# Cross-attention with residual and a top-two routed expert feed-forward

A Trainium2 kernel in raw Bass, and a series of changes to it. Each change is traced through the code, then its result is given.

Each engine runs its own `head`, then one `body` per batch, with the middle batches inside a hardware loop whose index is a register expression. Sync loads inputs, sends the three-part bfloat16 splits of queries and keys through DRAM into the stacked buffers `qst` and `kst`, and adds the row-maximum rows. Tensor makes projections, scores, values, transposes and router logits in PSUM; scalar evacuates and exponentiates; vector takes row maxima, normalises and adds residuals; gpsimd does splits, reciprocal roots and the low halves of weights and activations. Most buffers are single or doubled by batch parity, and counting semaphores such as `s_split`, `s_chunk` and `s_x2c` order writers and readers. After the batches, the expert feed-forward runs over four chunks of tokens and its sums go into `res`, which sync stores.

## The inputs

The reference program's inputs, by name, type and shape:

~~~text
x: float32 [8, 256, 128]
ctx_1024: float32 [8, 512, 128]
mask_BxSxS2_bf1: bool [8, 256, 512]
L0_xattn_Wq: float32 [128, 128]
L0_xattn_bq: float32 [128]
L0_xattn_Wk: float32 [128, 128]
L0_xattn_bk: float32 [128]
L0_xattn_Wv: float32 [128, 128]
L0_xattn_bv: float32 [128]
L0_xattn_Wo: float32 [128, 128]
L0_xattn_bo: float32 [128]
L0_ffn_router_w: float32 [128, 8]
L0_ffn_w1: float32 [8, 128, 256]
L0_ffn_w3: float32 [8, 128, 256]
L0_ffn_w2: float32 [8, 256, 128]
~~~

## The kernel

This version passes the check below. Parts that the changes do not touch are left out, as marked.

~~~python
from contextlib import ExitStack
import concourse.bass as bass
from concourse import mybir
ALU = mybir.AluOpType
ACT = mybir.ActivationFunctionType
AX = mybir.AxisListType
F32 = mybir.dt.float32
F32R = mybir.dt.float32r
BF16 = mybir.dt.bfloat16
I32 = mybir.dt.int32
U32 = mybir.dt.uint32
P = 128
def xattn_ffn_kernel(nc: bass.Bass, x, ctx_t, mask, wq_t, bq, wk_t, bk, wv_t, bv, wo_t, bo, router_w, w13, w2, out):
    B, S, D = x.shape
    S2 = ctx_t.shape[2]
    H, DH = 16, 8
    E = router_w.shape[1]
    WP, _, WN = w13.shape
    F = WN // 2
    NP = H // 2
    G = 2
    J = NP // G
    QT = S // P
    KC = S2 // P
    NT = B * QT
    FT = F // P
    PART = 3
    ROWS = 2 * 6 * DH
    KROWS = ROWS + 2 * PART
    CH = G * KC * J
    TILES = G * J * 2 * QT
    SHIFT = 14
    NST, NS, NPR = 3, 2, 8
    SCALE = float(DH) ** -0.5
    MASKED = 1.0e9 * float(DH) ** 0.5
    EPS = 1e-5
    TC = 4
    TT = NT // TC
    ROUTED = slice(0, NT - QT), slice(NT - QT, NT)
    LEAD = CH - 8
    assert CH == 32 and TILES == 32 and ROWS == 96 and QT * P * 2 == 512 and S2 == 512 and E == 8
    x_v = x.rearrange("b (t p) d -> p (b t) d", p=P)
    out_v = out.rearrange("b (t p) d -> p (b t) d", p=P)
    mask_v = mask.rearrange("b (t p) k -> p b t k", p=P)
    with ExitStack() as ctx:
        def sb(name, shape, dt):
            return ctx.enter_context(nc.sbuf_tensor(name, shape, dt))
        def pb(name, shape, dt):
            return ctx.enter_context(nc.psum_tensor(name, shape, dt))
        def sem(name):
            return ctx.enter_context(nc.semaphore(name))
# ... lines 52 to 63 left out
        bk_sb = sb("bk_sb", [P, 1], F32)
        bv_sb = sb("bv_sb", [P, 1], F32)
        bo_sb = sb("bo_sb", [P, D], F32)
        bvb = sb("bvb", [P, P], F32)
        obias = sb("obias", [P, D], F32)
        rw_sb = sb("rw_sb", [P, E], F32)
        ident = sb("ident", [P, P], F32)
        identb = sb("identb", [P, P], BF16)
        onesf = sb("onesf", [P, P], F32)
        stats = sb("stats", [P, 2, QT, 6], F32)
        mv = sb("mv", [P, 2, QT, 2], F32)
        vareps = sb("vareps", [P, 2, QT], F32)
        token = sb("token", [P, 32], F32)
        zero = sb("zero", [P, 1], F32)
        minus_half = sb("minus_half", [P, QT], F32)
        rstd = sb("rstd", [P, 2, QT], F32)
        xn = sb("xn", [P, QT, D], F32)
        xnT = sb("xnT", [P, S], F32)
        qf = [sb(f"qf{n}", [P, S], F32) for n in range(2)]
        kf = [sb(f"kf{n}", [P, S2], F32) for n in range(2)]
        qs = sb("qs", [P, PART, S], BF16)
        ks = sb("ks", [P, PART, S2], BF16)
        kst = [sb(f"kst{n}", [P, NP, S2], BF16) for n in range(2)]
        qst = [sb(f"qst{n}", [P, 2, NP, S], BF16) for n in range(2)]
        vx = [sb(f"vx{n}", [P, KC, NP, 2, 16], F32) for n in range(2)]
# ... lines 89 to 118 left out
        TERMS = ((0, 0, 3), (3, 0, 2), (5, 0, 1)), ((0, 0, 3), (3, 1, 2), (5, 2, 1))
        kd = nc.dram_tensor("k_stack", (6, 2 * DH, NP, S2), BF16, kind="Internal").ap()
        qd = nc.dram_tensor("q_stack", (2, 6, 2, DH, NP, S), BF16, kind="Internal").ap()
# ... lines 122 to 125 left out
        ps_b = pb("ps_b", [P, 512], F32)
        s_x = sem("s_x"); s_w = sem("s_w"); s_vo = sem("s_vo"); s_wf = [sem("s_wf0"), sem("s_wf1")]; s_wh = sem("s_wh"); s_wl = sem("s_wl"); s_w2 = sem("s_w2"); s_zero = sem("s_zero"); s_ctx = [sem("s_ctx0"), sem("s_ctx1")]; s_mask = [sem("s_mask0"), sem("s_mask1")]
        s_const = sem("s_const"); s_idz = sem("s_idz"); s_ones = sem("s_ones")
        s_bvb = sem("s_bvb"); s_obp = sem("s_obp"); s_ob = sem("s_ob"); s_resx = sem("s_resx")
        s_dve = sem("s_dve"); s_pool = sem("s_pool")
        s_mv1 = sem("s_mv1"); s_rs1 = sem("s_rs1"); s_mv2 = sem("s_mv2"); s_rs2 = sem("s_rs2")
        s_xn = sem("s_xn"); s_xnp = sem("s_xnp"); s_xnT = sem("s_xnT")
        s_qp = sem("s_qp"); s_qf = sem("s_qf"); s_kp = sem("s_kp"); s_kf = sem("s_kf")
        s_vp = sem("s_vp"); s_vx = sem("s_vx")
        s_split = sem("s_split"); s_dram = sem("s_dram"); s_stk = [sem("s_stk0"), sem("s_stk1")]
        s_mb = sem("s_mb"); s_mf = sem("s_mf"); s_flag = sem("s_flag")
        s_tile = sem("s_tile"); s_max = sem("s_max"); s_nsp = sem("s_nsp"); s_ntp = sem("s_ntp")
        s_nrow = sem("s_nrow"); s_nst = [sem("s_nst0"), sem("s_nst1")]
        s_chunk = sem("s_chunk"); s_exp = sem("s_exp"); s_pv = sem("s_pv"); s_raw = sem("s_raw")
        s_rt = sem("s_rt"); s_att = sem("s_att"); s_atp = sem("s_atp"); s_attT = sem("s_attT")
        s_op = sem("s_op"); s_res = sem("s_res"); s_xn2 = sem("s_xn2"); s_x2p = sem("s_x2p"); s_x2T = sem("s_x2T")
        s_x2h = sem("s_x2h"); s_x2c = sem("s_x2c"); s_lp = sem("s_lp"); s_lg = sem("s_lg")
        s_gap = sem("s_gap"); s_egap = sem("s_egap"); s_comb = sem("s_comb")
        s_g = sem("s_g"); s_u = sem("s_u"); s_act = sem("s_act"); s_hid = sem("s_hid"); s_eo = sem("s_eo")
        s_part = sem("s_part"); s_sum = sem("s_sum"); s_out = sem("s_out")
        tokens = []
        def carried(eng, s, value):
            eng.wait_ge(s, value)
            if not isinstance(value, int):
                tokens.append(0)
                cell = token[:, len(tokens) - 1:len(tokens)]
                if eng is nc.vector:
                    eng.memset(cell, 0.0)
                else:
                    eng.tensor_tensor(cell, zero[:, 0:1], zero[:, 0:1], ALU.add)
        class Chain:
            def __init__(self, s):
                self.s, self.base, self.n = s, 0, 0
            def mark(self, ins):
                self.n += 1
                ins.then_inc(self.s, 1)
            def settle(self, eng, wait=None):
                if wait is None:
                    eng.wait_ge(self.s, self.base + self.n)
                else:
                    wait(eng, self.s, self.base + self.n)
            def link(self, eng, ins):
                self.mark(ins)
                self.settle(eng)
        def batches(eng, head, body, chain=None, per_pair=0):
            head()
            body(0, 0)
            n0 = chain.n if chain else 0
            with eng.Fori(0, 2) as t:
                if chain:
                    chain.base, chain.n = n0 + t * per_pair, 0
# ... lines 177 to 184 left out
        def bank_of(c):
            return (c if c < SHIFT else c + 1) % NST, 2 if c in (SHIFT, SHIFT + 1) else 5 if c == SHIFT + 2 else 3
        def early(i, last):
            return not isinstance(i, int) or i < last
        def in_loop(i):
            return not isinstance(i, int) or 1 <= i < 5
        def later(i, first=1):
            return not isinstance(i, int) or i >= first
        block = ctx.enter_context(nc.Block())
        @block.sync
        def _(sp):
            def load_ctx(n, par):
                sp.dma_start(ctx_sb[par][:, :], ctx_t[n]).then_inc(s_ctx[par], 16)
            def load_mask(n, par):
                sp.dma_start(mask_sb[:, par], mask_v[:, n]).then_inc(s_mask[par], 16)
            def load_both(n, par):
                sp.wait_ge(s_mb, n - 1)
                sp.wait_ge(s_vp, n - 1)
                load_ctx(n, par)
                load_mask(n, par)
            def to_dram(n):
                if not isinstance(n, int) or n > 0:
                    for g in range(G):
                        sp.wait_ge(s_stk[g], 2 * 16 * n)
                sp.wait_ge(s_split, 6 * n + 3)
                for t, a, cnt in TERMS[1]:
                    for e in range(2):
                        sp.dma_start(qd[e, t:t + cnt, e].rearrange("t d p n -> (d p) t n"),
                                     qs[64 * e:64 * e + 64, a:a + cnt, :]).then_inc(s_dram, 16)
                sp.wait_ge(s_split, 6 * n + 6)
                for t, a, cnt in TERMS[0]:
                    sp.dma_start(kd[t:t + cnt].rearrange("t r p n -> (r p) t n"), ks[:, a:a + cnt, :]).then_inc(s_dram, 16)
                sp.wait_ge(s_dram, 16 * (9 * n + 11))
            def stack(n, g, par):
                if not isinstance(n, int) or n >= 2:
                    sp.wait_ge(s_chunk, CH * (n - 2) + CH // G * (g + 1))
                ps = slice(J * g, J * g + J)
                sp.dma_start(kst[par][0:ROWS, ps, :],
                             kd[:, :, ps].rearrange("t r p n -> (t r) p n")).then_inc(s_stk[g], 16)
                sp.dma_start(qst[par][0:ROWS, :, ps, :].rearrange("r e p n -> r e (p n)"),
                             qd[:, :, :, :, ps].rearrange("s t e d p n -> (t e d) s (p n)")).then_inc(s_stk[g], 16)
            def max_rows(n, g, par):
                sp.wait_ge(s_nrow, 2 * n + g + 1)
                for e in range(2):
                    r = PART * e
                    sp.dma_start(qst[par][ROWS + r:ROWS + r + PART, e, J * g:J * g + J, :],
                                 nrow[J * r:J * (r + PART), g, :]).then_inc(s_nst[g], 16)
            def head():
                sp.dma_start(x_sb[:, 0:QT, :], x_v[:, 0:QT, :]).then_inc(s_x, 16)
                sp.dma_start(wq_sb[:, :], wq_t).then_inc(s_w, 16)
                sp.dma_start(bq_sb[:, :], bq.rearrange("(p o) -> p o", o=1)).then_inc(s_w, 16)
                load_ctx(0, 0)
                sp.dma_start(wk_sb[:, :], wk_t).then_inc(s_w, 16)
                sp.dma_start(bk_sb[:, :], bk.rearrange("(p o) -> p o", o=1)).then_inc(s_w, 16)
                sp.wait_ge(s_zero, 1)
                for e in range(2):
                    sp.dma_start(qd[e, :, 1 - e].rearrange("t d p n -> t d (p n)"),
                                 qst[1][0:6 * DH, 0, :, :].rearrange("r p n -> r (p n)")).then_inc(s_dram, 16)
                load_mask(0, 0)
                sp.wait_ge(s_x, 16)
                sp.dma_start(x_sb[:, QT:NT, :], x_v[:, QT:NT, :]).then_inc(s_x, 16)
                for dst, src in ((wv_sb, wv_t), (wo_sb, wo_t), (rw_sb, router_w)):
                    sp.dma_start(dst[:, :], src).then_inc(s_vo, 16)
                sp.dma_start(bv_sb[:, :], bv.rearrange("(p o) -> p o", o=1)).then_inc(s_vo, 16)
                sp.dma_start(bo_sb[:, :], bo.rearrange("(o d) -> o d", o=1).partition_broadcast(P)).then_inc(s_vo, 16)
                load_mask(1, 1)
                load_ctx(1, 1)
                sp.wait_ge(s_dram, 32)
                to_dram(0)
                stack(0, 0, 0)
                stack(0, 1, 0)
                load_both(2, 0)
                to_dram(1)
                max_rows(0, 0, 0)
                stack(1, 0, 1)
            def weights(i):
                for h in range(2):
                    if not isinstance(i, int) or i > 1:
                        sp.wait_ge(s_wl, 2 * (i - 1))
                    sp.dma_start(wst[h][:, :], w13[2 * (i - 1) + h]).then_inc(s_wf[h], 16)
            def body(i, par):
                if early(i, 7):
                    stack(i + 1, 1, 1 - par)
                if in_loop(i):
                    weights(i)
                max_rows(i, 1, par)
                if early(i, 5):
                    load_both(i + 3, 1 - par)
                if early(i, 6):
                    to_dram(i + 2)
                if early(i, 7):
                    max_rows(i + 1, 0, 1 - par)
                if early(i, 6):
                    stack(i + 2, 0, par)
            batches(sp, head, body)
            sp.dma_start(w2_sb[:, :, :, :], w2.rearrange("e (f p) d -> p e f d", p=P)).then_inc(s_w2, 16)
            with sp.Fori(0, TC) as tc:
                sp.wait_ge(s_sum, E * tc + E)
                sp.dma_start(out_v[:, bass.ts(tc, TT), :], res[:, bass.ts(tc, TT), :]).then_inc(s_out, 16)
            sp.wait_ge(s_out, 16 * TC)
        @block.gpsimd
        def _(pool):
            chain = Chain(s_pool)
            def rstd_of(which, n, moments, done):
                pool.wait_ge(moments, n + 1)
                pool.tensor_tensor(rstd[:, which, :], vareps[:, which, :], minus_half[:, :], ALU.pow).then_inc(done, 1)
            def rounded(dst, src):
                return pool.tensor_tensor(dst, src, zero[:, 0:1].to_broadcast(list(src.shape)), ALU.add)
            def split(n, par, between=None):
                pool.wait_ge(s_dram, 16 * (9 * n + 2))
                for full, f, o, order in ((s_qf, qf[par], qs, (2, 1, 0)), (s_kf, kf[par], ks, (0, 1, 2))):
                    h, m, l = (o[:, a, :] for a in order)
                    done = 6 * n + (0 if o is qs else 3)
                    pool.wait_ge(full, n + 1)
                    rounded(h, f[:, :]).then_inc(s_split, 1)
# ... lines 300 to 306 left out
            def head():
                pool.memset(zero[:, :], 0.0)
                pool.memset(minus_half[:, :], -0.5).then_inc(s_idz, 1)
                pool.memset(ident[:, :], 0.0).then_inc(s_idz, 1)
                pool.memset(identb[:, :], 0.0).then_inc(s_idz, 1)
                pool.wait_ge(s_idz, 3)
                for n, t in enumerate((ident, identb)):
                    pool.affine_select(out=t[:, :], in_=t[:, :], compare_op=ALU.not_equal, fill=1.0, base=0,
                                       pattern=[[-1, P]], channel_multiplier=1).then_inc(s_idz, 1)
                pool.iota(lanei[:, :], pattern=[[1, E]], base=0, channel_multiplier=0).then_inc(s_idz, 1)
                rstd_of(0, 0, s_mv1, s_rs1)
                pool.wait_ge(s_rs1, 1)
                for n in range(2):
                    pool.memset(kst[n][ROWS:P, :, :], 1.0).then_inc(s_const, 1)
                pool.wait_ge(s_const, 2)
                rstd_of(0, 1, s_mv1, s_rs1)
                rstd_of(0, 2, s_mv1, s_rs1)
                split(1, 1)
                pool.wait_ge(s_ob, 1)
                pool.wait_ge(s_x, 32)
                pool.tensor_tensor(res[:, :, :], x_sb[:, :, :],
                                   obias[:, :].rearrange("p (o d) -> p o d", o=1).to_broadcast([P, NT, D]),
                                   ALU.add).then_inc(s_resx, 1)
            def x2_parts(n):
                carried(pool, s_x2T, n + 1)
                pool.tensor_copy(x2h[:, bass.ts(n, S)], xt2[:, :]).then_inc(s_x2h, 1)
                carried(pool, s_x2h, n + 1)
                pool.tensor_tensor(x2l[:, bass.ts(n, S)], xt2[:, :], x2h[:, bass.ts(n, S)], ALU.subtract).then_inc(s_x2c, 1)
            def body(i, par):
                def second():
                    rstd_of(1, i - 1, s_mv2, s_rs2)
                if early(i, 6):
                    split(i + 2, par, second if later(i) else None)
                elif later(i):
                    second()
                if early(i, 5):
                    rstd_of(0, i + 3, s_mv1, s_rs1)
                if later(i):
                    x2_parts(i - 1)
                if in_loop(i):
                    for h in range(2):
                        m = 2 * (i - 1) + h
                        carried(pool, s_wh, m + 1)
                        pool.tensor_tensor(wl[:, bass.ds(m, 1), :].rearrange("p o n -> p (o n)"), wst[h][:, :],
                                           wh[:, bass.ds(m, 1), :].rearrange("p o n -> p (o n)"),
                                           ALU.subtract).then_inc(s_wl, 1)
            batches(pool, head, body, chain, 4)
            for tc in range(TC):
                for e in range(E):
# ... lines 356 to 362 left out
                    r = res[:, tc * TT:(tc + 1) * TT, :]
                    pool.tensor_tensor(r, r, part[e % 2][:, :].rearrange("q (t d) -> q t d", t=TT), ALU.add).then_inc(s_sum, 1)
        @block.tensor
        def _(pe):
            def xn_turn(n):
                pe.wait_ge(s_xn, n + 1)
                for t in range(QT):
                    ins = pe.transpose(ps_b[:, t * P:(t + 1) * P], xn[:, t, :], ident[:, :])
                ins.then_inc(s_xnp, 1)
            def q_proj(n):
                pe.wait_ge(s_xnT, n + 1)
                pe.matmul(ps_b[:, 0:S], wq_sb[:, :], xnT[:, :], start=True, stop=True).then_inc(s_qp, 1)
            def k_proj(n, par):
                pe.wait_ge(s_qf, n + 1)
                pe.wait_ge(s_ctx[par], 8 * (n - par) + 16)
                pe.matmul(ps_b[:, :], wk_sb[:, :], ctx_sb[par][:, :], start=True, stop=True).then_inc(s_kp, 1)
            def v_proj(n, par):
                for c in range(KC):
                    ins = pe.matmul(ps_b[:, c * D:(c + 1) * D], ctx_sb[par][:, c * P:(c + 1) * P], wv_sb[:, :],
                                    start=True, stop=True)
                ins.then_inc(s_vp, 1)
            def mask_sum(n, par):
                pe.wait_ge(s_mb, n + 1)
                both = not isinstance(n, int) or n > 0
                if both:
                    pe.matmul(ps_b[0:1, 0:1], msum[:, 1 - par:2 - par], onesf[:, 0:1], start=True, stop=False)
                pe.matmul(ps_b[0:1, 0:1], msum[:, par:par + 1], onesf[:, 0:1], start=not both, stop=True).then_inc(s_mf, 1)
            def turn_max(n, g, bank):
                pe.wait_ge(s_nsp, 2 * n + g + 1)
                for t in range(QT):
                    ins = pe.transpose(bank[:, :].bitcast(BF16)[0:2 * PART * J, t * P:(t + 1) * P],
                                       nsp[:, g, 2 * t:2 * t + 2].rearrange("p e a j -> p (e a j)"), identb[:, :])
                ins.then_inc(s_ntp, 1)
# ... lines 396 to 407 left out
            def chunk(n, c, par, masked):
# ... lines 409 to 412 left out
                if not isinstance(n, int) or n > 0 or c >= NST:
                    pe.wait_ge(s_exp, CH * n + c - bank_of(c)[1] + 1)
                bank = ps_t[bank_of(c)[0]]
                ks_ = slice(kc * P, (kc + 1) * P)
                ins = pe.matmul(bank[:, :].rearrange("k (e q) -> k e q", e=2), kst[par][0:KROWS, p, ks_],
                                qst[par][0:KROWS, :, p, :], start=True, stop=not masked)
                if masked:
                    for t in range(QT):
                        ins = pe.matmul(
# ... lines 422 to 424 left out
                            start=False, stop=(t == QT - 1))
                ins.then_inc(s_chunk, 1)
            def values(n, k, par):
                g, kc = k // 4, k % 4
                pe.wait_ge(s_exp, CH * n + 4 * k + 4)
                if k == 0:
                    pe.wait_ge(s_vx, n + 1)
# ... lines 432 to 438 left out
            def turn_raw(n, g):
                pe.wait_ge(s_raw, 2 * n + g + 1)
                for a in range(2 * QT):
                    ins = pe.transpose(ps_a[:, a * P:(a + 1) * P], raw[:, a * P:(a + 1) * P], ident[:, :])
                ins.then_inc(s_rt, 1)
# ... lines 444 to 455 left out
            def turn_xn2(n):
                pe.wait_ge(s_xn2, n + 1)
                for t in range(QT):
                    ins = pe.transpose(ps_a[:, t * P:(t + 1) * P], xn2[:, t, :], ident[:, :])
                ins.then_inc(s_x2p, 1)
            def router(n):
                pe.wait_ge(s_x2T, n + 1)
                for t in range(QT):
                    ins = pe.matmul(ps_a[:, t * E:(t + 1) * E], xt2[:, t * P:(t + 1) * P], rw_sb[:, :],
                                    start=True, stop=True)
                ins.then_inc(s_lp, 1)
            def tile_at(i, par, s, masked):
                if s + LEAD < TILES:
                    tile(i, s + LEAD, par, masked)
                elif early(i, 7):
                    tile(i + 1, s + LEAD - TILES, 1 - par, masked)
# ... lines 472 to 517 left out
            def either(cond, emit):
                with pe.If(cond > 0):
                    emit(True)
                with pe.Else():
                    emit(False)
            def head():
                pe.wait_ge(s_idz, 6)
                xn_turn(0)
                pe.wait_ge(s_w, 16 * 4)
                q_proj(0)
                k_proj(0, 0)
                pe.wait_ge(s_kf, 1)
                mask_sum(0, 0)
                pe.wait_ge(s_flag, 1)
                mask_sum(1, 1)
                pe.wait_ge(s_vo, 16 * 5)
                pe.wait_ge(s_flag, 2)
                v_proj(0, 0)
                pe.wait_ge(s_bvb, 1)
                pe.matmul(ps_a[:, 0:D], bvb[:, :], wo_sb[:, :], start=True, stop=True).then_inc(s_obp, 1)
                pe.wait_ge(s_vx, 1)
                xn_turn(1)
                q_proj(1)
                pe.wait_ge(s_const, 2)
                def first_tiles(masked):
                    for s in range(LEAD):
                        tile(0, s, 0, masked)
                        if s == 1:
                            k_proj(1, 1)
                        if s == 8:
                            pe.wait_ge(s_kf, 2)
                            xn_turn(2)
                        if s == 11:
                            q_proj(2)
                        if s == 14:
                            k_proj(2, 0)
                        if s == 18:
                            pe.wait_ge(s_ob, 1)
                            turn_max(0, 0, ps_a)
                either(pe.value_load(flag[0:1, 0:1]), first_tiles)
            def body(i, par):
                last = i + 1 if early(i, 7) else i
                either(pe.value_load(flag[0:1, bass.ds(last, 1)]), lambda masked: steps(i, par, masked))
# ... lines 561 to 563 left out
            eo = [ps_b, ps_pv]
            pe.wait_ge(s_wl, WP)
            pe.wait_ge(s_w2, 16)
            pe.wait_ge(s_x2c, B - 1)
            pe.wait_ge(s_exp, CH * B)
            pe.wait_ge(s_max, TILES * B)
            WE = WP // 2
# ... lines 571 to 617 left out
            chunk_of_tokens(0, True)
            pe.wait_ge(s_x2c, B)
            with pe.Fori(1, TC) as tc:
                chunk_of_tokens(tc, False)
        @block.scalar
        def _(act):
            def mask_bias(n, par):
                act.wait_ge(s_mask[par], 8 * (n - par) + 16)
                if not isinstance(n, int) or n >= 2:
                    act.wait_ge(s_mf, n)
                act.activation(mbias[:, n], mask_sb[:, par], ACT.Copy, bias=-MASKED, scale=MASKED,
                               accum_out=msum[:, par:par + 1]).then_inc(s_mb, 1)
            def xnT_copy(n):
                act.wait_ge(s_xnp, n + 1)
                act.activation(xnT[:, :], ps_b[:, 0:S], ACT.Copy).then_inc(s_xnT, 1)
            def q_copy(n, par):
                act.wait_ge(s_qp, n + 1)
                if not isinstance(n, int) or n >= 2:
                    act.wait_ge(s_split, 6 * (n - 2) + 3)
                act.activation(qf[par][:, :], ps_b[:, 0:S], ACT.Identity, bias=bq_sb[:, :]).then_inc(s_qf, 1)
            def k_copy(n, par):
                act.wait_ge(s_kp, n + 1)
                if not isinstance(n, int) or n >= 2:
                    act.wait_ge(s_split, 6 * (n - 2) + 6)
                act.activation(kf[par][:, :], ps_b[:, :], ACT.Identity, bias=bk_sb[:, :]).then_inc(s_kf, 1)
            def v_copy(n, par):
                act.wait_ge(s_vp, n + 1)
                if not isinstance(n, int) or n >= 2:
                    act.wait_ge(s_pv, 8 * (n - 1))
                act.activation(vx[par][:, :, :, :, 0:DH].rearrange("k c p e d -> k (c p e) d"),
                               ps_b[:, :].rearrange("k (h d) -> k h d", d=DH), ACT.Copy).then_inc(s_vx, 1)
            def nrow_copy(n, g, bank):
                act.wait_ge(s_ntp, 2 * n + g + 1)
                if not isinstance(n, int) or n > 0:
                    act.wait_ge(s_nst[g], 2 * 16 * n)
                act.activation(nrow[:, g, :], bank[:, :].bitcast(BF16)[0:2 * PART * J, 0:S],
                               ACT.Copy).then_inc(s_nrow, 1)
            def exp(n, c):
                act.wait_ge(s_chunk, CH * n + c + 1)
                k = (CH * n + c - NPR) // 4 if isinstance(n, int) else 8 * n + (c - NPR) // 4
                if not isinstance(n, int) or k >= 0:
                    act.wait_ge(s_pv, k + 1)
                act.activation(probs[c % NPR][:, :], ps_t[bank_of(c)[0]][:, :], ACT.Exp, scale=SCALE).then_inc(s_exp, 1)
            def raw_copy(n, g):
                act.wait_ge(s_pv, 8 * n + 4 * g + 4)
                if not isinstance(n, int) or n > 0 or g > 0:
                    act.wait_ge(s_rt, 2 * n + g)
                act.activation(raw[:, :], ps_pv[:, :], ACT.Copy).then_inc(s_raw, 1)
            def attT_copy(n):
                act.wait_ge(s_atp, n + 1)
                act.activation(attT[:, :], ps_a[:, 0:S], ACT.Copy).then_inc(s_attT, 1)
            def xt2_copy(n):
                act.wait_ge(s_x2p, n + 1)
                if not isinstance(n, int) or n > 0:
                    act.wait_ge(s_x2c, n)
                    act.wait_ge(s_lp, n)
                act.activation(xt2[:, :], ps_a[:, 0:S], ACT.Copy).then_inc(s_x2T, 1)
            def head():
                xnT_copy(0)
                act.wait_ge(s_w, 16 * 4)
                q_copy(0, 0)
                k_copy(0, 0)
                mask_bias(0, 0)
                mask_bias(1, 1)
                act.wait_ge(s_zero, 2)
                v_copy(0, 0)
                xnT_copy(1)
                q_copy(1, 1)
                k_copy(1, 1)
                xnT_copy(2)
                q_copy(2, 0)
                k_copy(2, 0)
                nrow_copy(0, 0, ps_a)
            def exp_gap(k):
                act.wait_ge(s_gap, k + 1)
                ts = ROUTED[k]
                act.activation(egap[:, ts], gap[:, ts], ACT.Exp).then_inc(s_egap, 1)
            def body(i, par):
                for s in range(CH):
                    exp(i, s)
                    if s == 1 and early(i, 6):
                        mask_bias(i + 2, par)
                    if s == 2 and later(i):
                        raw_copy(i - 1, 1)
                    if s == 6 and later(i):
                        attT_copy(i - 1)
                    if s == 10:
                        nrow_copy(i, 1, ps_b)
                    if s == 13 and early(i, 7):
                        v_copy(i + 1, 1 - par)
                    if s == 16 and later(i):
                        xt2_copy(i - 1)
                    if s == 18:
                        raw_copy(i, 0)
                    if s == 21 and early(i, 5):
                        xnT_copy(i + 3)
                    if s == 23 and early(i, 5):
                        q_copy(i + 3, 1 - par)
                    if s == 25 and early(i, 7):
                        nrow_copy(i + 1, 0, ps_a)
                    if s == 26 and early(i, 5):
                        k_copy(i + 3, 1 - par)
                    if s == 24 and not early(i, 7):
                        exp_gap(0)
                    if s in (28, 30) and in_loop(i):
                        h = (s - 28) // 2
                        act.wait_ge(s_wf[h], 16 * i)
                        act.activation(wh[:, bass.ds(2 * (i - 1) + h, 1), :].rearrange("p o n -> p (o n)"), wst[h][:, :],
                                       ACT.Copy).then_inc(s_wh, 1)
            batches(act, head, body)
            raw_copy(B - 1, 1)
            def silu(tc, u, first):
                act.wait_ge(s_g, 2 * E * tc + u + 1)
                if not first:
                    act.wait_ge(s_hid, 2 * E * tc + u - 1)
                act.activation(act_sb[u % 2][:, :], (ps_t, ps_s)[u % 2][0][:, :], ACT.Silu).then_inc(s_act, 1)
# ... lines 734 to 740 left out
                    if first and u == FT * 7 - 1:
                        exp_gap(1)
            chunk_of_tokens(0, True)
            with act.Fori(1, TC) as tc:
                chunk_of_tokens(tc, False)
        @block.vector
        def _(dve):
            chain = Chain(s_dve)
            def moments(which, n, done, stages=range(3)):
                src = (x_sb, res)[which]
                for stage in stages:
                    if stage:
                        chain.settle(dve, carried if stage == 1 else None)
                    if stage == 0:
                        for t in range(QT):
                            ins = dve.bn_stats(stats[:, which, t, :], src[:, 2 * n + t, :])
                        chain.mark(ins)
                    elif stage == 1:
                        for t in range(QT):
                            ins = dve.bn_aggr(mv[:, which, t, :], stats[:, which, t, :])
                        chain.mark(ins)
                    else:
                        dve.tensor_scalar(vareps[:, which, :], mv[:, which, :, 1], EPS, None, ALU.add).then_inc(done, 1)
            def scaled(which, src, dst, done):
                for t in range(QT):
                    ins = dve.tensor_scalar(dst[:, t, :], src[t], mv[:, which, t, 0:1], rstd[:, which, t:t + 1],
                                            ALU.subtract, ALU.mult)
                ins.then_inc(done, 1)
            def norm1(n):
                dve.wait_ge(s_rs1, n + 1)
                if not isinstance(n, int) or n > 0:
                    dve.wait_ge(s_xnp, n)
                scaled(0, [x_sb[:, 2 * n + t, :] for t in range(QT)], xn, s_xn)
            def norm2(n):
                dve.wait_ge(s_rs2, n + 1)
                if not isinstance(n, int) or n > 0:
                    dve.wait_ge(s_x2p, n)
                scaled(1, [res[:, 2 * n + t, :] for t in range(QT)], xn2, s_xn2)
            def row_max(n, s):
                g, j, e, t = s // 16, s // 4 % 4, s // 2 % 2, s % 2
                dve.wait_ge(s_tile, TILES * n + s + 1)
                dve.tensor_reduce(nmax[:, g, 2 * t + e, j:j + 1], ps_s[s % NS][:, :], AX.X, ALU.max,
                                  negate=True).then_inc(s_max, 1)
            def max_parts(n, g, stages=range(3)):
                src = nmax[:, g]
                h, m, l = (nsp[:, g, :, a, :] for a in range(PART))
                for stage in stages:
                    if stage == 0:
                        dve.wait_ge(s_max, TILES * n + 16 * (g + 1))
                        if not isinstance(n, int) or n > 0:
                            dve.wait_ge(s_ntp, 2 * n + g - 1)
                        chain.link(dve, dve.tensor_copy(h, src))
                        chain.mark(dve.tensor_tensor(nrest[:, :, :], src, h, ALU.subtract))
                    elif stage == 1:
                        chain.settle(dve)
                        chain.link(dve, dve.tensor_copy(m, nrest[:, :, :]))
                        chain.mark(dve.tensor_tensor(nrest[:, :, :], nrest[:, :, :], m, ALU.subtract))
                    else:
                        chain.settle(dve)
                        dve.tensor_copy(l, nrest[:, :, :]).then_inc(s_nsp, 1)
            def mask_flag(n):
                dve.wait_ge(s_mf, n + 1)
                dve.tensor_scalar(flag[0:1, bass.ds(n, 1)], ps_b[0:1, 0:1], 0.0, None, ALU.is_lt).then_inc(s_flag, 1)
            def normalise(n, g):
                dve.wait_ge(s_rt, 2 * n + g + 1)
                if g == 0 and (not isinstance(n, int) or n > 0):
                    dve.wait_ge(s_atp, n)
                for e in range(2):
                    v = ps_a[:, 2 * P * e:2 * P * (e + 1)].rearrange("q (t j r) -> q t j r", t=QT, j=J)
                    ins = dve.reciprocal(rec[:, e], v[:, :, :, 16 * e + DH])
                chain.link(dve, ins)
                for e in range(2):
                    v = ps_a[:, 2 * P * e:2 * P * (e + 1)].rearrange("q (t j r) -> q t j r", t=QT, j=J)
                    ins = dve.tensor_tensor(
                        att[:, :, e, J * g:J * g + J, :], v[:, :, :, 16 * e:16 * e + DH],
                        rec[:, e].rearrange("q t (j o) -> q t j o", o=1).to_broadcast([P, QT, J, DH]), ALU.mult)
                ins.then_inc(s_att, 1)
            def residual(n):
                dve.wait_ge(s_op, n + 1)
                if isinstance(n, int) and n == 0:
                    dve.wait_ge(s_resx, 1)
                r = res[:, bass.ts(n, QT), :]
                dve.tensor_tensor(r, ps_a[:, 0:QT * D].rearrange("q (t d) -> q t d", t=QT), r, ALU.add).then_inc(s_res, 1)
            def norm2_moments(n, stages):
                if 0 in stages:
                    carried(dve, s_res, n + 1)
                moments(1, n, s_mv2, stages)
            def logits_copy(n):
                dve.wait_ge(s_lp, n + 1)
                dve.tensor_copy(logits[:, bass.ts(n, QT), :],
                                ps_a[:, 0:QT * E].rearrange("q (t e) -> q t e", t=QT)).then_inc(s_lg, 1)
            def route_top(k):
                ts = ROUTED[k]
# ... lines 834 to 840 left out
            def route(k):
# ... lines 842 to 848 left out
                dve.wait_ge(s_egap, k + 1)
                chain.link(dve, dve.tensor_scalar(gate[:, 1, ts], egap[:, ts], 1.0, None, ALU.add))
                chain.link(dve, dve.reciprocal(gate[:, 0, ts], gate[:, 1, ts]))
                chain.link(dve, dve.tensor_tensor(gate[:, 1, ts], egap[:, ts], gate[:, 0, ts], ALU.mult))
                shape = [P, ts.stop - ts.start, E]
                def over(ap):
                    return ap.rearrange("q (t o) -> q t o", o=1).to_broadcast(shape)
                for r, c in ((0, comb), (1, comb2)):
# ... lines 857 to 859 left out
                    chain.link(dve, dve.tensor_tensor(c[:, ts, :], c[:, ts, :], over(gate[:, r, ts]), ALU.mult))
                chain.link(dve, dve.tensor_tensor(comb[:, ts, :], comb[:, ts, :], comb2[:, ts, :], ALU.add))
            def split_first():
                for full, f, o, order in ((s_qf, qf[0], qs, (2, 1, 0)), (s_kf, kf[0], ks, (0, 1, 2))):
# ... lines 864 to 866 left out
                    ins.then_inc(s_split, 1)
                    dve.wait_ge(s_split, 1 if o is qs else 4)
                    chain.link(dve, dve.tensor_tensor(f[:, :], f[:, :], h, ALU.subtract))
                    dve.tensor_copy(m, f[:, :]).then_inc(s_split, 1)
                    dve.wait_ge(s_split, 2 if o is qs else 5)
                    dve.tensor_tensor(l, f[:, :], m, ALU.subtract).then_inc(s_split, 1)
            def max_at(i, s):
                if s + LEAD < TILES:
                    row_max(i, s + LEAD)
                elif early(i, 7):
                    row_max(i + 1, s + LEAD - TILES)
            def head():
                dve.memset(qst[1][:, :, :, :], 0.0).then_inc(s_zero, 1)
                dve.wait_ge(s_x, 16)
                moments(0, 0, s_mv1)
                dve.memset(onesf[:, :], 1.0).then_inc(s_ones, 1)
                norm1(0)
                dve.memset(qst[0][ROWS:P, :, :, :], 0.0)
                dve.memset(vx[0][:, :, :, :, :], 1.0)
                split_first()
                dve.memset(vx[1][:, :, :, :, :], 1.0).then_inc(s_zero, 1)
                dve.wait_ge(s_x, 32)
                moments(0, 1, s_mv1)
                mask_flag(0)
                mask_flag(1)
                dve.wait_ge(s_ones, 1)
                dve.wait_ge(s_vo, 16 * 5)
                dve.tensor_scalar(bvb[:, :], onesf[:, :], bv_sb[:, 0:1], None, ALU.mult).then_inc(s_bvb, 1)
                norm1(1)
                moments(0, 2, s_mv1)
                dve.wait_ge(s_obp, 1)
                dve.tensor_tensor(obias[:, :], ps_a[:, 0:D], bo_sb[:, :], ALU.add).then_inc(s_ob, 1)
                norm1(2)
                for s in range(LEAD):
                    row_max(0, s)
                    if s in (15, 16):
                        max_parts(0, 0, [0] if s == 15 else [1, 2])
            def body(i, par):
                for s in range(CH):
                    max_at(i, s)
                    if s == 2 and early(i, 6):
                        mask_flag(i + 2)
                    if s == 4 and later(i):
                        normalise(i - 1, 1)
                    if s in (7, 8, 9):
                        max_parts(i, 1, [s - 7])
                    if s == 8 and later(i):
                        residual(i - 1)
                    if s in (10, 11) and later(i):
                        norm2_moments(i - 1, [0] if s == 10 else [1, 2])
                    if s == 13 and later(i):
                        norm2(i - 1)
                    if s in (15, 16) and early(i, 5):
                        moments(0, i + 3, s_mv1, [0] if s == 15 else [1, 2])
                    if s == 19 and early(i, 5):
                        norm1(i + 3)
                    if s == 19 and later(i):
                        logits_copy(i - 1)
                    if s == 20 and not early(i, 7):
                        route_top(0)
                    if s == 22:
                        normalise(i, 0)
                    if s == 24 and not early(i, 7):
                        route(0)
                    if s in (23, 24) and early(i, 7):
                        max_parts(i + 1, 0, [0] if s == 23 else [1, 2])
            batches(dve, head, body, chain, 2 * (1 + 2 + 4 + 2 + 1 + 4))
            def gated(tc, u, first):
# ... lines 935 to 973 left out
def kernel(x, ctx_1024, mask_BxSxS2_bf1, L0_xattn_Wq, L0_xattn_bq, L0_xattn_Wk, L0_xattn_bk, L0_xattn_Wv, L0_xattn_bv,
# ... lines 975 to 978 left out
    def turned(w):
        return np.ascontiguousarray(np.asarray(w).T)
    d = L0_xattn_Wv.shape[0]
    def regrouped(a, order):
        a = np.asarray(a)
        lead = a.shape[:-1]
        axes = tuple(range(len(lead))) + tuple(len(lead) + o for o in order)
        return np.ascontiguousarray(a.reshape(*lead, 2, 8, 8).transpose(axes).reshape(*lead, d))
    def by_two(w):
        return w.reshape(4, 2, *w.shape[1:]).transpose(0, 2, 1, 3).reshape(4, w.shape[1], -1)
# ... lines 989 to 1002 left out
    ins = {n: nc.dram_tensor(f"in_{n}", a.shape, mybir.dt.from_np(a.dtype), kind="ExternalInput").ap()
           for n, a in arrays.items()}
    out = nc.dram_tensor("out_x", arrays["x"].shape, F32, kind="ExternalOutput").ap()
# ... lines 1006 to 1009 left out
~~~

## The check

Each version is built for the chip and then run in the instruction-level simulator with its race detector on. The run must end, and the outputs must be finite and agree with the reference within bounds. A version can fail by a data race (a PSUM bank conflict among them), a semaphore race, a deadlock, NaN or inf, wrong values, a read of memory that it has not written, or a refusal by the build. The simulator fills memory that was never written with NaN and refuses most reads of bytes that still belong to an earlier tile.

## Change 1, to the kernel above

~~~diff
--- before.py
+++ after.py
@@ -259,19 +259,17 @@
                 stack(1, 0, 1)
             def weights(i):
                 for h in range(2):
-                    if not isinstance(i, int) or i > 1:
-                        sp.wait_ge(s_wl, 2 * (i - 1))
                     sp.dma_start(wst[h][:, :], w13[2 * (i - 1) + h]).then_inc(s_wf[h], 16)
             def body(i, par):
                 if early(i, 7):
                     stack(i + 1, 1, 1 - par)
-                if in_loop(i):
-                    weights(i)
                 max_rows(i, 1, par)
                 if early(i, 5):
                     load_both(i + 3, 1 - par)
                 if early(i, 6):
                     to_dram(i + 2)
+                if in_loop(i):
+                    weights(i)
                 if early(i, 7):
                     max_rows(i + 1, 0, 1 - par)
                 if early(i, 6):
@@ -668,9 +666,6 @@
                 act.activation(attT[:, :], ps_a[:, 0:S], ACT.Copy).then_inc(s_attT, 1)
             def xt2_copy(n):
                 act.wait_ge(s_x2p, n + 1)
-                if not isinstance(n, int) or n > 0:
-                    act.wait_ge(s_x2c, n)
-                    act.wait_ge(s_lp, n)
                 act.activation(xt2[:, :], ps_a[:, 0:S], ACT.Copy).then_inc(s_x2T, 1)
             def head():
                 xnT_copy(0)
@@ -773,8 +768,6 @@
                 scaled(0, [x_sb[:, 2 * n + t, :] for t in range(QT)], xn, s_xn)
             def norm2(n):
                 dve.wait_ge(s_rs2, n + 1)
-                if not isinstance(n, int) or n > 0:
-                    dve.wait_ge(s_x2p, n)
                 scaled(1, [res[:, 2 * n + t, :] for t in range(QT)], xn2, s_xn2)
             def row_max(n, s):
                 g, j, e, t = s // 16, s // 4 % 4, s // 2 % 2, s % 2
~~~

The change drops the `s_wl` wait in `weights` and issues those loads after `to_dram`, and drops the `s_x2c` and `s_lp` waits in `xt2_copy` and the `s_x2p` wait in `norm2`. Two things are to be checked: whether `wst` is refilled only after gpsimd's subtraction into `wl` has read it, and whether `xt2` is overwritten only after `x2_parts` and `router` have read the previous batch.

`weights(i)` refills `wst[h]`, which gpsimd's subtraction read at the end of pass i-1. `weights` now follows `to_dram(i + 2)`, which waits for `s_split` at 6(i+2)+6. There are six increments per batch, and those of batch i+2 come from `split(i + 2, ...)`, issued in gpsimd's pass i, behind that subtraction. The Trainium skill's page "GPSIMD Engine Reference" has each core finish its share of one instruction before the next, with completion needing all eight cores. The counted splits therefore prove the subtraction done. Scalar's read is older: `carried(pool, s_wh, m + 1)` precedes the subtraction.

`xt2_copy(n)` waits for `turn_xn2(n)`, which waits for `norm2(n)`, which waits for `s_rs2` at n+1. Gpsimd issues that `rstd_of` in pass n+1 (for batch 7, after the passes), behind `x2_parts(n-1)` of pass n, so its reads are over. Vector waits for `s_lp` at n in `logits_copy(n-1)`, step 19 of pass n, before `norm2(n)` at step 13 of pass n+1, so `router(n-1)` is over. That router needed `xt2_copy(n-1)`, hence `turn_xn2(n-1)`, so `xn2` is free as well.

Verdict: it passes the check.

Result: the version passed the check.

## Change 2, to the kernel above

~~~diff
--- before.py
+++ after.py
@@ -73,7 +73,7 @@
         stats = sb("stats", [P, 2, QT, 6], F32)
         mv = sb("mv", [P, 2, QT, 2], F32)
         vareps = sb("vareps", [P, 2, QT], F32)
-        token = sb("token", [P, 32], F32)
+        token = sb("token", [P, 2], F32)
         zero = sb("zero", [P, 1], F32)
         minus_half = sb("minus_half", [P, QT], F32)
         rstd = sb("rstd", [P, 2, QT], F32)
@@ -143,16 +143,13 @@
         s_gap = sem("s_gap"); s_egap = sem("s_egap"); s_comb = sem("s_comb")
         s_g = sem("s_g"); s_u = sem("s_u"); s_act = sem("s_act"); s_hid = sem("s_hid"); s_eo = sem("s_eo")
         s_part = sem("s_part"); s_sum = sem("s_sum"); s_out = sem("s_out")
-        tokens = []
         def carried(eng, s, value):
             eng.wait_ge(s, value)
             if not isinstance(value, int):
-                tokens.append(0)
-                cell = token[:, len(tokens) - 1:len(tokens)]
                 if eng is nc.vector:
-                    eng.memset(cell, 0.0)
+                    eng.memset(token[:, 0:1], 0.0)
                 else:
-                    eng.tensor_tensor(cell, zero[:, 0:1], zero[:, 0:1], ALU.add)
+                    eng.tensor_tensor(token[:, 1:2], minus_half[:, 0:1], minus_half[:, 0:1], ALU.add)
         class Chain:
             def __init__(self, s):
                 self.s, self.base, self.n = s, 0, 0
~~~

The change shrinks `token` to two columns, gives `carried` one fixed column per engine instead of a new cell per call, and makes gpsimd's add read `minus_half` instead of `zero`. Two things are to be checked: whether repeated writes of one `token` column by its engine are ordered without a further wait, and whether `minus_half` is fully written before gpsimd's add in `carried` reads it.

In a loop pass the values given to `carried` are not Python integers, so every gpsimd call writes `token[:, 1:2]`. `x2_parts` calls it twice. The second call waits for `s_x2h`, raised by the `pool.tensor_copy` issued after the first add, so the first write is covered. Next come the subtraction that raises `s_x2c`, for which gpsimd does not wait here, and `carried(pool, s_wh, m + 1)`, which writes the column a third time. `s_wh` is raised by scalar's copy into `wh`. The newest gpsimd instruction known complete is still the `x2h` copy, one before the second add, so nothing orders the third write after the second.

`minus_half` is filled in gpsimd's `head` by a memset that raises `s_idz`. With those of `ident` and `identb`, three raises precede `pool.wait_ge(s_idz, 3)`, so it is complete before any loop pass.

On the chip each core takes its own 16 partitions in order and both adds store the same sum, so no harm would follow; under the simulator's rule the pair of `token` writes is a data race.

Verdict: it fails with a data race.

Result: the version failed with a data race.

~~~text
RaceCondition: Single-core race (core 0)
WRITE(token) without proper synchronization with prior op WRITE(token) which is Pool instruction #48, but this WRITE is only synchronized with Pool instructions through #47.
Prior Instruction I-513 :  PL TensorTensor wait:S[s_x2h]>=R[Pool_tmp_490] out=[dt.float32@token_set+1:[[2, 128], [1, 1]]] in=[dt.float32@minus_half_set:[[2, 128], [1, 1]], dt.float32@minus_half_set:[[2, 128], [1, 1]]] op=AluOpType.add 
Current Instruction I-522 :  PL TensorTensor wait:S[s_wh]>=R[Pool_tmp_519] out=[dt.float32@token_set+1:[[2, 128], [1, 1]]] in=[dt.float32@minus_half_set:[[2, 128], [1, 1]], dt.float32@minus_half_set:[[2, 128], [1, 1]]] op=AluOpType.add 
~~~

## Change 3, on top of change 1

~~~diff
--- before.py
+++ after.py
@@ -810,8 +810,6 @@
                 ins.then_inc(s_att, 1)
             def residual(n):
                 dve.wait_ge(s_op, n + 1)
-                if isinstance(n, int) and n == 0:
-                    dve.wait_ge(s_resx, 1)
                 r = res[:, bass.ts(n, QT), :]
                 dve.tensor_tensor(r, ps_a[:, 0:QT * D].rearrange("q (t d) -> q t d", t=QT), r, ALU.add).then_inc(s_res, 1)
             def norm2_moments(n, stages):
@@ -894,6 +892,7 @@
                     row_max(0, s)
                     if s in (15, 16):
                         max_parts(0, 0, [0] if s == 15 else [1, 2])
+                dve.wait_ge(s_resx, 1)
             def body(i, par):
                 for s in range(CH):
                     max_at(i, s)
~~~

The change removes the conditional `s_resx` wait from `residual` and places an unconditional one at the end of vector's `head`. Two things are to be checked: whether gpsimd can reach its write of `res` while vector waits at the end of `head`, and whether that write is complete before the first `residual` reads and updates `res`.

Gpsimd writes all of `res` in the last instruction of its `head`, behind `split(1, 1)`, `pool.wait_ge(s_ob, 1)` and `pool.wait_ge(s_x, 32)`. `split` waits for `s_dram` at 16*(9+2) = 176: two zero fills and the nine transfers of `to_dram(0)`, fed by vector's `split_first`. Its `s_qf` and `s_kf` counts of 2 come from `q_copy(1, 1)` and `k_copy(1, 1)`, whose projections tensor makes in its own `head` after `norm1(1)`. The third `s_mv1` and the one `s_ob` come from `moments(0, 2, s_mv1)` and the `obias` add; `s_x` reaches 32 with sync's two loads of `x_sb`. Every contribution from vector stands above the new `dve.wait_ge(s_resx, 1)`, so that wait holds none of them back.

`s_resx` is raised by the `tensor_tensor` whose output is `res[:, :, :]`, and such an increment fires on completion, with the data in SBUF on all eight cores. Vector's `head` precedes all its bodies, and `residual` is called from `body`. The first read and update of `res` thus follow a finished write, whatever type `n` has.

Verdict: it passes the check.

Result: the version passed the check.

## Change 4, to the kernel above

~~~diff
--- before.py
+++ after.py
@@ -73,7 +73,7 @@
         stats = sb("stats", [P, 2, QT, 6], F32)
         mv = sb("mv", [P, 2, QT, 2], F32)
         vareps = sb("vareps", [P, 2, QT], F32)
-        token = sb("token", [P, 32], F32)
+        token = sb("token", [P, 2], F32)
         zero = sb("zero", [P, 1], F32)
         minus_half = sb("minus_half", [P, QT], F32)
         rstd = sb("rstd", [P, 2, QT], F32)
@@ -143,16 +143,13 @@
         s_gap = sem("s_gap"); s_egap = sem("s_egap"); s_comb = sem("s_comb")
         s_g = sem("s_g"); s_u = sem("s_u"); s_act = sem("s_act"); s_hid = sem("s_hid"); s_eo = sem("s_eo")
         s_part = sem("s_part"); s_sum = sem("s_sum"); s_out = sem("s_out")
-        tokens = []
         def carried(eng, s, value):
             eng.wait_ge(s, value)
             if not isinstance(value, int):
-                tokens.append(0)
-                cell = token[:, len(tokens) - 1:len(tokens)]
                 if eng is nc.vector:
-                    eng.memset(cell, 0.0)
+                    eng.memset(token[:, 0:1], 0.0)
                 else:
-                    eng.tensor_tensor(cell, zero[:, 0:1], zero[:, 0:1], ALU.add)
+                    eng.tensor_tensor(token[:, 1:2], minus_half[:, 0:1], minus_half[:, 0:1], ALU.add)
         class Chain:
             def __init__(self, s):
                 self.s, self.base, self.n = s, 0, 0
@@ -224,6 +221,8 @@
                 sp.dma_start(qst[par][0:ROWS, :, ps, :].rearrange("r e p n -> r e (p n)"),
                              qd[:, :, :, :, ps].rearrange("s t e d p n -> (t e d) s (p n)")).then_inc(s_stk[g], 16)
             def max_rows(n, g, par):
+                if later(n, 2):
+                    sp.wait_ge(s_chunk, CH * (n - 2) + CH // G * (g + 1))
                 sp.wait_ge(s_nrow, 2 * n + g + 1)
                 for e in range(2):
                     r = PART * e
~~~

The change gives `carried` one fixed `token` column per engine, with gpsimd's add reading `minus_half`, and adds an `s_chunk` wait to `max_rows`. Two things are to be checked: whether repeated writes of one `token` column by its engine are ordered without a further wait, and whether the `s_chunk` count in `max_rows` can always be reached without the rows that call has yet to send.

Gpsimd's `carried` now adds into `token[:, 1:2]` whenever its value is a loop expression. Within one pass the printed calls run: `s_x2T`, then `s_x2h` after the copy into `x2h`, then, past the subtraction into `x2l`, `s_wh` for the first weight half. The `s_x2h` wait proves the copy finished, and with it the older first add. The second add comes after that copy. Before the third add gpsimd waits only for `s_wh`, which scalar raises on its copy of `wst`; no count in between shows the second add complete. Two writes of one column stand unordered.

The `s_chunk` count in `max_rows` is CH*(n-2) + 16*(g+1), no more than 32*(n-1), so it counts no chunk of batch n. From n = 2 sync already waited for the same number in `stack` for that batch and half, issued earlier, and for batch 1 in the loop the count is 0; the rows still to be sent are not needed.

Each core serves its own partitions in order and stores the same sum each time, so a chip would be unharmed. The simulator demands an ordering between the two `token` writes, and their pair is a data race.

Verdict: it fails with a data race.

Result: the version failed with a data race.

~~~text
RaceCondition: Single-core race (core 0)
WRITE(token) without proper synchronization with prior op WRITE(token) which is Pool instruction #48, but this WRITE is only synchronized with Pool instructions through #47.
Prior Instruction I-530 :  PL TensorTensor wait:S[s_x2h]>=R[Pool_tmp_507] out=[dt.float32@token_set+1:[[2, 128], [1, 1]]] in=[dt.float32@minus_half_set:[[2, 128], [1, 1]], dt.float32@minus_half_set:[[2, 128], [1, 1]]] op=AluOpType.add 
Current Instruction I-539 :  PL TensorTensor wait:S[s_wh]>=R[Pool_tmp_536] out=[dt.float32@token_set+1:[[2, 128], [1, 1]]] in=[dt.float32@minus_half_set:[[2, 128], [1, 1]], dt.float32@minus_half_set:[[2, 128], [1, 1]]] op=AluOpType.add 
~~~

## Change 5, to the kernel above

~~~diff
--- before.py
+++ after.py
@@ -259,19 +259,17 @@
                 stack(1, 0, 1)
             def weights(i):
                 for h in range(2):
-                    if not isinstance(i, int) or i > 1:
-                        sp.wait_ge(s_wl, 2 * (i - 1))
                     sp.dma_start(wst[h][:, :], w13[2 * (i - 1) + h]).then_inc(s_wf[h], 16)
             def body(i, par):
                 if early(i, 7):
                     stack(i + 1, 1, 1 - par)
-                if in_loop(i):
-                    weights(i)
                 max_rows(i, 1, par)
                 if early(i, 5):
                     load_both(i + 3, 1 - par)
                 if early(i, 6):
                     to_dram(i + 2)
+                if in_loop(i):
+                    weights(i)
                 if early(i, 7):
                     max_rows(i + 1, 0, 1 - par)
                 if early(i, 6):
@@ -750,7 +748,7 @@
                 src = (x_sb, res)[which]
                 for stage in stages:
                     if stage:
-                        chain.settle(dve, carried if stage == 1 else None)
+                        chain.settle(dve)
                     if stage == 0:
                         for t in range(QT):
                             ins = dve.bn_stats(stats[:, which, t, :], src[:, 2 * n + t, :])
@@ -817,8 +815,6 @@
                 ins.then_inc(s_att, 1)
             def residual(n):
                 dve.wait_ge(s_op, n + 1)
-                if isinstance(n, int) and n == 0:
-                    dve.wait_ge(s_resx, 1)
                 r = res[:, bass.ts(n, QT), :]
                 dve.tensor_tensor(r, ps_a[:, 0:QT * D].rearrange("q (t d) -> q t d", t=QT), r, ALU.add).then_inc(s_res, 1)
             def norm2_moments(n, stages):
@@ -901,6 +897,7 @@
                     row_max(0, s)
                     if s in (15, 16):
                         max_parts(0, 0, [0] if s == 15 else [1, 2])
+                dve.wait_ge(s_resx, 1)
             def body(i, par):
                 for s in range(CH):
                     max_at(i, s)
~~~

The change drops the `s_wl` wait in `weights` and issues those loads after `to_dram`, settles `moments` without `carried`, and moves the `s_resx` wait from `residual` to the end of vector's `head`. Two things are to be checked: whether `wst` is refilled only after gpsimd's subtraction into `wl` has read it, and whether `bn_aggr` reads `stats` only after `bn_stats` has written it.

Gpsimd reads `wst[h]` in the subtraction into `wl`, last in its pass i-1. `weights(i)` now comes after `to_dram(i + 2)`, whose final `s_split` threshold is 6(i+2)+6. Batch i+2's six increments come from the split in gpsimd's pass i. Each core finishes its share of the subtraction before starting that split, and completion needs all cores, so the threshold proves the read over. `split` stands ahead of gpsimd's `s_wh` wait in the pass, so the later load closes no circle.

`moments` issues two `bn_stats` and marks the second, raising `s_dve` by 1; vector's queue is strict FIFO, so the first is covered. Before `bn_aggr`, `chain.settle(dve)` still executes `eng.wait_ge(self.s, self.base + self.n)`, and `self.n` includes that mark. `carried` made the same wait and then, in the loop, an unmarked memset of a `token` cell, so neither the counts nor the 2*14 marks per pair move.

For `res`, gpsimd's add raises `s_resx`, and its inputs from vector, `s_ob` among them, precede the new wait in `head`. That wait then precedes every `residual`.

Verdict: it passes the check.

Result: the version passed the check.

## Change 6, on top of change 3

~~~diff
--- before.py
+++ after.py
@@ -666,6 +666,9 @@
                 act.activation(attT[:, :], ps_a[:, 0:S], ACT.Copy).then_inc(s_attT, 1)
             def xt2_copy(n):
                 act.wait_ge(s_x2p, n + 1)
+                if not isinstance(n, int) or n > 0:
+                    act.wait_ge(s_x2c, n)
+                    act.wait_ge(s_lp, n)
                 act.activation(xt2[:, :], ps_a[:, 0:S], ACT.Copy).then_inc(s_x2T, 1)
             def head():
                 xnT_copy(0)
~~~

The change puts waits on `s_x2c` and `s_lp` back into `xt2_copy` for every batch after the first. Two things are to be checked: whether `x2_parts` and `router` of the previous batch can finish without anything scalar issues after these waits, and whether the counts `n` on `s_x2c` and `s_lp` cover every read of `xt2` that precedes its overwrite.

`xt2_copy(n)` runs in scalar's pass n+1 (for batch 7, after the passes) and first waits for `s_x2p` at n+1, raised by `turn_xn2(n)`. That transpose needs `norm2(n)`, which needs `s_rs2` at n+1. Gpsimd issues the matching `rstd_of` in pass n+1, after `x2_parts(n-1)` of pass n, and its cores finish in that order, so `s_x2c` has reached n. Vector waits for `s_lp` at n in `logits_copy(n-1)`, step 19 of pass n, ahead of `norm2(n)` at step 13 of pass n+1. Both counts are therefore in hand once the `s_x2p` wait passes, and the two restored waits need nothing that scalar issues later.

Gpsimd reads `xt2` twice per batch: the copy into `x2h`, then the subtraction that raises `s_x2c`, issued after a wait for `s_x2h`. One `s_x2c` increment thus covers both reads, and n covers batches 0 to n-1. `router` reads `xt2` in two matmuls and raises `s_lp` on the second; matmuls complete in program order, so n covers them likewise. Batch 0 has no earlier reader, and its count of 0 inside the loop is met at once.

Verdict: it passes the check.

Result: the version passed the check.

## Change 7, to the kernel above

~~~diff
--- before.py
+++ after.py
@@ -224,6 +224,8 @@
                 sp.dma_start(qst[par][0:ROWS, :, ps, :].rearrange("r e p n -> r e (p n)"),
                              qd[:, :, :, :, ps].rearrange("s t e d p n -> (t e d) s (p n)")).then_inc(s_stk[g], 16)
             def max_rows(n, g, par):
+                if later(n, 2):
+                    sp.wait_ge(s_chunk, CH * (n - 2) + CH // G * (g + 1))
                 sp.wait_ge(s_nrow, 2 * n + g + 1)
                 for e in range(2):
                     r = PART * e
~~~

The change adds a wait on `s_chunk` at the start of `max_rows`, with the same count that `stack` uses, for batches from 2 on and for every batch in the loop. Two things are to be checked: whether that `s_chunk` count can be reached without the `qst` rows that the waiting call has yet to send, and whether the count is already satisfied when the loop's first pass calls `max_rows` for batch 1.

The new count is CH*(n-2) + CH // G*(g+1), that is 32*(n-2) + 16*(g+1). For g = 1 it equals 32*(n-1), all chunks up to batch n-2; for g = 0 it is 16 less. No chunk of batch n is counted, and `max_rows(n, g, par)` has only batch n's rows to send. Sync has also met this number before: `stack(i + 2, 0, par)` in pass n-2 precedes `max_rows(i + 1, 0, 1 - par)` in pass n-1, and `stack(i + 1, 1, 1 - par)` in pass n-1 precedes `max_rows(i, 1, par)` in pass n. From n = 2 each `stack` waits for the identical count, and a semaphore that only rises still satisfies it.

Inside the loop `i` is an expression, so `later(n, 2)` is true even for batch 1. `max_rows(i, 1, par)` with n = 1 waits for 32*(1-2) + 16*2 = 0, which holds from the start. The other call of that pass has n = 2, g = 0 and waits for 16, already required by `stack` for batch 2 in pass 0. Sync is never held at the new line.

Verdict: it passes the check.

Result: the version passed the check.
